# A change to a kernel

A Trainium2 kernel in raw Bass. Each change is traced through the code before it is run; then its result is given, and at the end why.

## The inputs

From the reference program:

~~~python
kernel_name = 'mk_prb_d2_jaxref_r4_923ec0'
~~~

The reference program's inputs, by name, type and shape:

~~~text
L0_attn_X: float32 [2, 1024, 512]
L0_attn_Wq: float32 [512, 512]
L0_attn_Wk: float32 [512, 512]
L0_attn_Wv: float32 [512, 512]
L0_attn_Wo: float32 [512, 512]
L0_ffn_w_gate: float32 [2048, 512]
L0_ffn_w_up: float32 [2048, 512]
L0_ffn_w_down: float32 [512, 2048]
L1_attn_Wq: float32 [512, 512]
L1_attn_Wk: float32 [512, 512]
L1_attn_Wv: float32 [512, 512]
L1_attn_Wo: float32 [512, 512]
L1_ffn_gate_w: float32 [1408, 512]
L1_ffn_up_w: float32 [1408, 512]
L1_ffn_down_w: float32 [512, 1408]
L1_ffn_gate_s: float32 [1408]
L1_ffn_up_s: float32 [1408]
L1_ffn_down_s: float32 [512]
~~~

## The kernel

This version passes the check below. Parts that the changes do not touch are left out, as marked.

~~~python
from contextlib import ExitStack
import concourse.bass as bass
from concourse import mybir
P = 128
B, T, D = 2, 1024, 512
H, DH = 16, 32
HG = P // DH
NG = H // HG
KC = D // P
RT = T // P
W = 512
NC = T // W
TPC = W // P
F0, F1 = 2048, 1408
CH = (F0 // P, F1 // P)
PAIRS = (2, 1)
EPS = 1e-5
SCALE = float(DH) ** -0.5
MASKED = -1e38
STACK = 3 * DH
SHIFT = STACK + 2
F32, F32R, BF16 = mybir.dt.float32, mybir.dt.float32r, mybir.dt.bfloat16
ALU = mybir.AluOpType
ACT = mybir.ActivationFunctionType
AX = mybir.AxisListType
NAT = [(qb, part, (min(qb + 1, TPC) if part == 0 else qb + 1 - TPC) * P)
       for qb in range(RT) for part in range(1 + (qb >= TPC))]
SETS = [(c, kb) for c in range(NC) for kb in range(TPC * (c + 1))]
GU_PARTS = 3
# ... lines 30 to 45 left out
def natural():
    return [[("nat", h, u)] for h in range(HG) for u in range(len(NAT))]
def weighted():
    st = [[[("st", 0, h) for h in two] for two in ((0, 1), (2, 3))]]
    for i in range(1, len(SETS) + 1):
        scores = [("st", i, h) for h in range(HG)] if i < len(SETS) else []
        now = [scores[:2] + [("pv", i - 1)], scores[2:] + [("sums", i - 1)]]
        c, kb = SETS[i - 1]
        if kb == TPC * (c + 1) - 1:
            now[-1].append(("heads", c))
        st.append(now)
    return st
def projections():
    proj = [[("proj", t)] for t in range(2 * NC)]
    proj[0].insert(0, ("v_slice", 1))
    proj[-1].append(("w", "A"))
    return proj
def output(c):
    out = [[("wo", c, i), ("add_wo", c, i)] for i in range(TPC)]
    if c == NC - 1:
        out[-1].append(("w", "O"))
    return out
def norms(layer, tiles, ahead=1):
    out = []
    for k, rt in enumerate(tiles):
        now = [("xn", layer, rt)] if k == 0 else []
        now += [("xn", layer, tiles[k + 1])] if k + 1 < len(tiles) else []
        out.append(now + [("norm", rt)])
    return out
FILL = {"turn0": (4, 26, 8, 7), "turn1": (3, 12, 4, 7), "tail0": (6, 26, 8, 14), "tail1": (6, 34, 8, 10)}
ENDS = ("prxprxxpsxpxxxwwww", "prxprxxpsxpxxxwwww")
SINGLES = {"turn0": (2, 2), "turn1": (2,), "tail0": (2, 2), "tail1": (2, 2, 1)}
def turn(layer, tail):
    name = ("turn", "tail")[tail] + str(layer)
    pieces = mlp(layer, SINGLES[name])
    a, b, c, d = FILL[name]
    e = len(pieces) - a - b - c - d
    take = iter(pieces)
    def some(k):
        return [next(take) for _ in range(k)]
    out = ([[("v_load", 1)]] if tail and layer == 0 else []) + some(a) + merged(natural(), some(b)) + some(c // 2) + [[("shift",)]] + some(c - c // 2)
    st = weighted()
    fill = some(2)
    out += st[0][:1] + fill[:1] + st[0][1:] + fill[1:] + [p for s in st[1:TPC + 1] for p in s]
    late = [p for s in st[TPC + 1:] for p in s]
    recip = [[("recip", 0, 0)], [("recip", 0, 1), ("scaled", 0)]]
    late = late[:1] + recip[:1] + late[1:2] + recip[1:] + late[2:6] + output(0) + late[6:]
    out += some(2) + merged(late, some(e - 4))
    if not tail:
        p = projections()
        kinds = {"p": iter(projections()), "x": iter(some(d)), "w": iter(output(1)),
                 "r": iter([[("recip", 1, 0)], [("recip", 1, 1)]]), "s": iter([[("scaled", 1)]])}
        end = [next(kinds[k]) for k in ENDS[layer]]
        out += [[s for s in piece if s[0] != "w"] for piece in end] + [[("w", k)] for k in "UDOA"]
        return [s for piece in out for s in piece]
    chain = [[("recip", 1, 0)], [("recip", 1, 1)], [("scaled", 1)]]
    rest = some(d)
    if layer == 0:
        chain += [[("stats", 1, 0), ("v_weights", 1)]]
        out += merged(chain, rest[:8])
        rest = rest[8:]
        out += merged(output(1) + norms(1, range(TPC)), rest)
    else:
        out += merged(chain, rest[:6]) + [[("store", 0)], [("x_next",)]] + merged(output(1), rest[6:]) + [[("store", 1)]]
    return [s for piece in out for s in piece]
def merged(a, b):
    out, k = [], 0
    for i, piece in enumerate(a):
        out.append(piece)
        while k < len(b) and (k + 1) * len(a) <= (i + 1) * len(b):
            out.append(b[k])
            k += 1
    return out + b[k:]
def opening(layer):
# ... lines 120 to 123 left out
    proj = [("proj", t) for t in range(2 * NC)]
    values = [("values", rt) for rt in range(RT)]
    later = norms(layer, range(TPC, RT))
    out += [("stats", layer, 1), proj[0]] + values[:2]
    for k in range(TPC):
        out += later[k] + values[k + 2:k + 3] * (k < 2)
    out += [("keep", 1)] * (layer == 0)
    out += [proj[1], values[4], proj[2], values[5], values[6], proj[3], values[7]]
    for k, x in enumerate(out):
        if x[0] == "values":
            out[k] = x + (max(0, sum(y[0] == "norm" and y[1] >= TPC for y in out[:k]) - max(0, x[1] + 1 - TPC)),)
    return out + [("w", "A"), ("v_slice", 0)]
ADDS = {
    "v_load": {"d_wv": 16},
    "v_weights": {"d_rope": 16, "v_wv": 1, "g_wv": 1},
    "stats": {"v_chain": 2 * TPC + 5, "v_var": 1, "a_std": 1},
    "keep": {"a_keep": 1},
    "x_next": {"d_x0": 16, "d_x1": 16},
    "xn": {"v_xn": 1},
    "norm": {"p_xt": 1, "a_xh": 1, "v_dfree": 1},
    "values": {"p_v": 1, "a_val": 1},
    "v_slice": {"d_v": 16},
    "proj": {"p_proj": 1, "v_pfree": 1, "v_chain": 2, "v_rope": 1, "a_rh": 1, "g_rl": 1},
    "nat": {"p_nat": 1, "v_max": 1},
    "shift": {"v_chain": 2, "v_m": 1, "p_shift": 1, "v_shift": 1, "d_shift": 32},
    "st": {"p_st": 1, "a_exp": 1},
    "pv": {},
    "sums": {"p_pv": 1},
    "heads": {"a_heads": 1},
# ... lines 153 to 156 left out
    "part": {},
    "gate": {"p_gate": 1, "a_tanh": 1},
    "up": {"p_up": 1},
    "gated": {"v_gate": 1, "v_h": 1, "a_hh": 1, "g_hl": 1},
    "down": {"p_down": 1},
    "add_down": {"v_dfree": 1},
    "w": {"v_hi": 1, "g_lo": 1},
    "store": {},
}
STACKS = 3 * 16
SLOTS = {"open0": "A0", "turn0": "G1 U0 D1 G0 U1 D0 O1 A0", "tail0": "G1 U0 D1 G0 U1 O0 D1",
         "open1": "A0", "turn1": "G1 U0 D1 O0 A1", "tail1": "G1 U0 D1 G0 U1 D0 G1 U0 O1 D0"}
SPLITS_OPEN = "ADOGU"
SEMS = sorted({x for a in ADDS.values() for x in a} | {"raw0", "g_ds", "raw1", "d_x0", "d_x1", "d_out"} | {f"d_stack{h}" for h in range(HG)})
CREDIT = {s: 0 if s[0] == "d" or s[:3] == "raw" else 1 for s in SEMS}
CREDIT.update(v_dfree=2, g_hl=2, d_out=16)
class Count:
    def __init__(self):
        self.n = dict(CREDIT)
        self.n["v_hi"] += len(SPLITS_OPEN)
        self.n["g_lo"] += len(SPLITS_OPEN)
        for s_ in ("raw0", "d_x0", "d_x1"):
            self.n[s_] += 16 if s_ == "raw0" else 0
        self.loops = []
        self.bases = {}
        self.split = 0
        self.d = 0
    def dk(self):
        self.d += 1
        return (self.d - 1) % 2
    def ready(self, kind):
        return self.base("g_lo") + self.w_ready[kind]
    def __call__(self, sem, k=0):
        return self.base(sem) + (self.n[sem] + k)
    def base(self, sem):
        if sem not in self.bases:
            v = 0
            for i, per in self.loops:
                v = i * per[sem] + v
            self.bases[sem] = self.eng.snap(v)
        return self.bases[sem]
    def did(self, step, region):
        for sem, k in ADDS[step[0]].items():
# ... lines 200 to 209 left out
def total(parts):
    c = Count()
    before = dict(c.n)
    for region, steps, times in parts:
        for _ in range(times):
            c.split = 0
            for s in steps:
                c.did(s, region)
    return {k: c.n[k] - before[k] for k in c.n}
REGIONS = []
for _l in (0, 1):
    REGIONS += [(f"open{_l}", opening(_l), 1), (f"turn{_l}", turn(_l, False), NG - 1), (f"tail{_l}", turn(_l, True), 1)]
LAYER = {region: int(region[-1]) for region, _, _ in REGIONS}
MLP_STEP = {"turn0": 2 * PAIRS[0], "turn1": 2 * PAIRS[1]}
# ... lines 224 to 228 left out
        for region, steps, times in REGIONS:
# ... lines 230 to 236 left out
    plan, scaled = {}, {}
    for i, (region, g, k, kind, slot, own) in enumerate(seq[:len(seq) // 2]):
# ... lines 239 to 248 left out
SIZES_OF = tuple(SINGLES[f"turn{_l}"] * (NG - 1) + SINGLES[f"tail{_l}"] for _l in (0, 1))
PLAN, SCALED = plan_loads()
def last_splits(region):
    names = [r for r, _, _ in REGIONS]
    i = names.index(region)
    ways = [[x for r in names[:i] for x in SLOTS[r].split()]]
    if i == 0:
        ways = [[x for r in names for x in SLOTS[r].split()]]
    if REGIONS[i][2] > 1:
        ways.append(ways[0] + SLOTS[region].split())
    ways = [list(SPLITS_OPEN) + w_ for w_ in ways]
    if i == 0:
        ways.append(list(SPLITS_OPEN))
    return {k: min([x[0] for x in reversed(w_)].index(k) for w_ in ways) for k in "AOGUD"}
PER_BATCH = total(REGIONS)
def two_layers(nc, x, wqk, wo, wv, wgate, wup, wdown, rope, scales, down_s, out):
    ctx = ExitStack()
    with ctx:
        def sb(name, shape, dt=F32):
            return ctx.enter_context(nc.sbuf_tensor(name, shape, dt))
        def bank(name):
            return ctx.enter_context(nc.psum_tensor(name, [P, W], F32))
        sem = {s: ctx.enter_context(nc.semaphore(s)) for s in SEMS}
        s_const = ctx.enter_context(nc.semaphore("s_const"))
        d_const = ctx.enter_context(nc.semaphore("d_const"))
        s_vconst = ctx.enter_context(nc.semaphore("s_vconst"))
# ... lines 275 to 278 left out
        raw = sb("raw", [P, 2, 2 * W])
        wqkh, wqkl = sb("wqkh", [P, 2, KC, P], F32R), sb("wqkl", [P, 2, KC, P], F32R)
        woh, wol = sb("woh", [P, D], F32R), sb("wol", [P, D], F32R)
        wgh, wgl = sb("wgh", [P, 2, KC, P], F32R), sb("wgl", [P, 2, KC, P], F32R)
        wuh, wul = sb("wuh", [P, 2, KC, P], F32R), sb("wul", [P, 2, KC, P], F32R)
        wdh, wdl = sb("wdh", [P, 2, D], F32R), sb("wdl", [P, 2, D], F32R)
        QS, KS = sb("QS", [P, HG, T], F32R), sb("KS", [P, HG, T], F32R)
        wvh = QS[:, 0:2, :].rearrange("p a (b n) -> p (a b) n", n=D)
        wvl = QS[:, 2:4, :].rearrange("p a (b n) -> p (a b) n", n=D)
        swapped = sb("swapped", [P, W])
        trig = sb("trig", [P, 2, T])
        wv_raw = trig[:, :, :].rearrange("p a (b n) -> p (a b) n", n=D)
        pr = sb("pr", [P, 8, W])
        flat_h = [pr[:, 2 * NC * k:2 * NC * k + NC, :].rearrange("p c n -> p (c n)") for k in range(2)]
        flat_l = [pr[:, 2 * NC * k + NC:2 * NC * (k + 1), :].rearrange("p c n -> p (c n)") for k in range(2)]
        xn = sb("xn", [P, 2, D])
        heads, denom = sb("heads", [P, W]), sb("denom", [P, W])
# ... lines 296 to 309 left out
        st = sb("st", [P, NC, 6, TPC])
        sc = sb("sc", [P, CH[1], 2])
        half_gs, both_s = sb("half_gs", [P, CH[1]]), sb("both_s", [P, CH[1]])
        S = [bank("S0"), bank("S1")]
        G, U = bank("G"), bank("U")
        Dk = [bank("D0"), bank("D1")]
        O, E = bank("O"), bank("E")
        NB = S + [O, E]
        SPLIT_TO = {"A": (wqkh, wqkl), "O": (woh, wol), "G": (wgh, wgl), "U": (wuh, wul), "D": (wdh, wdl)}
        SIZE = {"A": 2 * W, "O": W, "G": 2 * W, "U": 2 * W, "D": 2 * W}
        FREED_BY = {"A": "p_proj", "O": "p_wo", "G": "p_gate", "U": "p_up", "D": "p_down"}
        def flat(t):
            return t[:, :] if len(t.shape) == 2 else t[:, :, :].rearrange("p a b -> p (a b)") \
                if len(t.shape) == 3 else t[:, :, :, :].rearrange("p a b c -> p (a b c)")
        FIRST = {"A": raw[:, 0, :], "O": heads[:, :], "D": tt[:, :, :].rearrange("p a b -> p (a b)"),
                 "G": pr[:, 4:6, :].rearrange("p a b -> p (a b)"), "U": pr[:, 6:8, :].rearrange("p a b -> p (a b)")}
        d_first = {k: ctx.enter_context(nc.semaphore(f"d_first_{k}")) for k in SPLITS_OPEN[1:]}
        def load(sp, kind, at, dst, done):
            dst = dst[:, 0:SIZE[kind]]
            if kind in "AO":
                src = (wqk if kind == "A" else wo)[bass.ds(at, 1), :, :].rearrange("a p n -> p (a n)")
            else:
                src = {"G": wgate, "U": wup, "D": wdown}[kind][bass.ds(at, 2), :, :].rearrange("a p n -> p a n")
                dst = dst.rearrange("p (a n) -> p a n", a=2)
            sp.dma_start(dst, src).then_inc(sem[done] if done else d_first[kind], 16)
        def walk(eng, part):
            with eng.Fori(0, B) as b:
                n = Count()
                n.eng, n.b = eng, b
                n.loops.append((b, PER_BATCH))
                n.part = part
                for region, steps, times in REGIONS:
                    n.region, n.layer = region, LAYER[region]
                    n.split, n.d, n.turns = 0, 0, NG - 1 if region[:4] == "tail" else 0
                    n.turns_w = 0
                    n.w_ready = {k: n.n["g_lo"] - d for k, d in last_splits(region).items()}
                    n.bases = {}
                    if times == 1:
                        walk_steps(n, steps)
                        continue
                    start = dict(n.n)
                    with eng.Fori(0, times) as g:
                        per = total([(region, steps, 1)])
                        n.loops.append((g, per))
                        n.bases = {}
                        n.turns = n.turns_w = g
                        walk_steps(n, steps)
                        n.loops.pop()
                    for k in start:
                        n.n[k] = start[k] + times * (n.n[k] - start[k])
        def walk_steps(n, steps):
            for s in steps:
                if s[0] in n.part:
                    n.part[s[0]](n, *s[1:])
                n.did(s, n.region)
                if s[0] == "w":
                    n.w_ready[s[1]] = n.n["g_lo"]
        def chunk(n, j, fc):
            at = n.turns * (2 * PAIRS[1]) + (2 * j + fc)
            return bass.ds(at, 1)
        def proj_bank(n, t):
            return S[t % 2] if n.region[:4] == "open" else NB[t]
        block = ctx.enter_context(nc.Block())
        @block.sync
        def _(sp):
# ... lines 375 to 385 left out
            load(sp, "G", 2, raw[:, 1, :], "raw1")
            sp.wait_ge(sem["g_lo"], CREDIT["g_lo"] + 1)
            load(sp, "A", 1, raw[:, 0, :], "raw0")
            def v_load(n, layer):
                sp.wait_ge(sem["g_rl"], n("g_rl"))
                sp.dma_start(wv_raw, wv[layer].rearrange("p (c n) -> p c n", c=KC)).then_inc(sem["d_wv"], 16)
            def v_weights(n, layer):
                sp.wait_ge(sem["g_wv"], n("g_wv", 1))
                sp.dma_start(trig[:, :, :], rope[layer]).then_inc(sem["d_rope"], 16)
            def rows(dram, n, c):
                return dram[bass.ds(n.b, 1), c * W:(c + 1) * W, :].rearrange("a (t p) d -> p (a t) d", p=P)
            def x_next(n):
                sp.wait_ge(sem["d_v"], n("d_v"))
                for c in range(NC):
                    sp.dma_start(val[:, c * TPC:(c + 1) * TPC, :],
                                 x[bass.ds(n.b + 1, 1), c * W:(c + 1) * W, :].rearrange("a (t p) d -> p (a t) d", p=P)) \
                        .then_inc(sem[f"d_x{c}"], 16)
            def v_slice(n, ahead):
                sp.wait_ge(sem["p_pv"], n("p_pv"))
                sp.wait_ge(sem["a_val"], n("a_val"))
                sp.dma_start(vh[:, :, :], val[:, :, bass.ds((n.turns + ahead) * P, P)]).then_inc(sem["d_v"], 16)
            def proj(n, t):
                if t % NC < NC - 1:
                    return
                qk = t // NC
                flats = ((flat_h, flat_h, flat_l), (flat_h, flat_l, flat_h))[qk]
                sp.wait_ge(sem["g_rl"], n("g_rl", 1))
                if n.region[:4] == "open" and qk:
                    sp.wait_ge(sem["p_v"], n("p_v", 1))
                for h in range(HG):
                    for r, src in enumerate(flats):
                        sp.dma_start((KS, QS)[qk][r * DH:(r + 1) * DH, h, :].bitcast(F32),
                                     src[qk][h * DH:(h + 1) * DH, :]).then_inc(sem[f"d_stack{h}"], 16)
            def shift(n):
                sp.wait_ge(sem["v_shift"], n("v_shift", 1))
                for k in range(2):
                    sp.dma_start(QS[STACK + k:STACK + k + 1, :, :].rearrange("o h (q n) -> o (h q) n", n=P).bitcast(F32),
                                 mt[k * HG * RT:(k + 1) * HG * RT, :].bitcast(F32)).then_inc(sem["d_shift"], 16)
            def w(n, kind):
                slot, nxt, at = PLAN[n.region][n.split]
                sp.wait_ge(sem["g_lo"], n("g_lo", 1))
                load(sp, nxt, n.turns_w * (1 if nxt in "AO" else MLP_STEP.get(n.region, 0)) + at, raw[:, slot, :], f"raw{slot}")
            def store(n, c):
                sp.wait_ge(sem["v_dfree"], n("v_dfree"))
                sp.dma_start(rows(out, n, c), xres[:, c * TPC:(c + 1) * TPC, :]).then_inc(sem["d_out"], 16)
            walk(sp, dict(v_load=v_load, v_weights=v_weights, x_next=x_next, v_slice=v_slice, proj=proj, shift=shift, w=w, store=store))
            sp.wait_ge(sem["d_out"], CREDIT["d_out"] + 16 * NC * B)
            for k in range(2):
                sp.wait_ge(sem[f"raw{k}"], 16 * (k == 0) + B * PER_BATCH[f"raw{k}"] + 16)
            for c in range(NC):
                sp.wait_ge(sem[f"d_x{c}"], 16 * (B + 1))
        @block.scalar
        def _(act):
            def stats(n, layer, c):
                act.wait_ge(sem["v_var"], n("v_var", 1))
                act.activation(st[:, c, 1, :], st[:, c, 0, :], ACT.Sqrt).then_inc(sem["a_std"], 1)
            def keep(n, c):
                act.wait_ge(sem[f"d_x{c}"], n(f"d_x{c}", 16))
                act.wait_ge(sem["d_out"], n("d_out"))
                act.copy(xres[:, c * TPC:(c + 1) * TPC, :], val[:, c * TPC:(c + 1) * TPC, :]) \
                    .then_inc(sem["a_keep"], 1)
            def norm(n, rt):
                act.wait_ge(sem["p_xt"], n("p_xt", 1))
                act.copy(xh[:, :, rt * P:(rt + 1) * P], Dk[n.dk()][:, :].rearrange("p (c n) -> p c n", c=KC)) \
                    .then_inc(sem["a_xh"], 1)
            def values(n, rt, behind):
                act.wait_ge(sem["p_v"], n("p_v", 1))
                if n.layer == 0 and rt % TPC == 0:
                    act.wait_ge(sem["a_keep"], n("a_keep"))
                act.copy(val[:, rt, :], (O, E)[rt % 2][:, :]).then_inc(sem["a_val"], 1)
            def other_bank(n, *_):
                n.dk()
            def proj(n, t):
                act.wait_ge(sem["v_rope"], n("v_rope", 1))
                cols = slice((t % NC) * W, (t % NC + 1) * W)
                act.copy(flat_h[t // NC][:, cols].bitcast(F32R), flat_l[t // NC][:, cols]).then_inc(sem["a_rh"], 1)
            def st_(n, i, h):
                c, kb = SETS[i]
                skip = max(0, kb - TPC * c) * P
                act.wait_ge(sem["p_st"], n("p_st", 1))
                act.wait_ge(sem["p_pv"], n("p_pv"))
                act.activation(pr[:, (i * HG + h) % 8, skip:W], S[h % 2][:, skip:W], ACT.Exp, scale=SCALE) \
                    .then_inc(sem["a_exp"], 1)
            def heads_(n, c):
                act.wait_ge(sem["p_pv"], n("p_pv"))
                act.wait_ge(sem["g_al"], n("g_al"))
                act.copy(heads[:, :], O[:, :])
                act.copy(denom[:, :], E[:, :]).then_inc(sem["a_heads"], 1)
            def scaled(n, c):
                act.wait_ge(sem["v_heads"], n("v_heads", 1))
                act.wait_ge(sem["p_wo"], n("p_wo"))
                act.copy(ah[:, :], heads[:, :]).then_inc(sem["a_ah"], 1)
            def gate(n, j, blk, fc, nfc):
                act.wait_ge(sem["p_gate"], n("p_gate", 1))
                act.wait_ge(sem["g_hl"], n("g_hl", -1))
                par = (blk * nfc + fc) % 2
                act.activation(tt[:, par, :], G[:, :], ACT.Tanh,
                               scale=half_gs[:, chunk(n, j, fc)] if n.layer else 0.5).then_inc(sem["a_tanh"], 1)
            def gated(n, j, blk, fc, nfc):
                act.wait_ge(sem["v_h"], n("v_h", 1))
                act.wait_ge(sem["p_down"], n("p_down"))
                act.copy(hh[:, fc, :], tt[:, (blk * nfc + fc) % 2, :]).then_inc(sem["a_hh"], 1)
            act.wait_ge(s_vconst, 2)
            walk(act, dict(stats=stats, keep=keep, norm=norm, values=values, proj=proj, st=st_, heads=heads_, gate=gate,
                           gated=gated, scaled=scaled, down=other_bank, wo=other_bank))
        @block.gpsimd
        def _(pool):
            pool.wait_ge(d_const, 32)
            pool.memset(ident[:, :], 1.0).then_inc(s_const, 1)
            pool.memset(ident_b[:, :], 1.0).then_inc(s_const, 1)
            pool.memset(mask_q[:, :], 0.0).then_inc(s_const, 1)
            pool.memset(mask_k[:, :], 0.0).then_inc(s_const, 1)
            pool.wait_ge(s_const, 4)
            for t in (ident, ident_b):
                pool.affine_select(out=t[:, :], in_=t[:, :], pattern=[[1, P]], compare_op=ALU.is_equal, fill=0.0,
                                   base=0, channel_multiplier=-1).then_inc(s_const, 1)
            pool.affine_select(out=mask_q[:, :], in_=mask_q[:, :], pattern=[[-1, P]], compare_op=ALU.is_ge,
                               fill=MASKED, base=0, channel_multiplier=1).then_inc(s_const, 1)
            pool.affine_select(out=mask_k[:, :], in_=mask_k[:, :], pattern=[[1, P]], compare_op=ALU.is_ge,
                               fill=MASKED, base=0, channel_multiplier=-1).then_inc(s_const, 1)
            def low(kind, src):
                hi, lo = SPLIT_TO[kind]
                return pool.tensor_tensor(flat(lo), src[:, 0:SIZE[kind]], flat(hi).bitcast(F32), ALU.subtract)
            for i, kind in enumerate(SPLITS_OPEN):
                pool.wait_ge(sem["v_hi"], CREDIT["v_hi"] + i + 1)
                low(kind, FIRST[kind]).then_inc(sem["g_lo"], 1)
            def v_weights(n, layer):
                pool.wait_ge(sem["v_wv"], n("v_wv", 1))
                pool.tensor_tensor(wvl, wv_raw, wvh.bitcast(F32), ALU.subtract).then_inc(sem["g_wv"], 1)
            def w(n, kind):
                slot = PLAN[n.region][n.split][0]
                if SCALED[n.region, n.split]:
                    pool.wait_ge(sem[f"raw{slot}"], n(f"raw{slot}", 16))
                    for fc in range(2):
                        half = raw[:, slot, fc * D:(fc + 1) * D]
                        ins = pool.tensor_tensor(half, half, ds[:, :], ALU.mult)
                    ins.then_inc(sem["g_ds"], 1)
                pool.wait_ge(sem["v_hi"], n("v_hi", 1))
                low(kind, raw[:, slot, :]).then_inc(sem["g_lo"], 1)
            def gated(n, j, blk, fc, nfc):
                pool.wait_ge(sem["a_hh"], n("a_hh", 1))
                pool.tensor_tensor(hl[:, fc, :], tt[:, (blk * nfc + fc) % 2, :], hh[:, fc, :].bitcast(F32), ALU.subtract) \
                    .then_inc(sem["g_hl"], 1)
            def proj(n, t):
                pool.wait_ge(sem["a_rh"], n("a_rh", 1))
                cols = slice((t % NC) * W, (t % NC + 1) * W)
                lo = flat_l[t // NC][:, cols]
                pool.tensor_tensor(lo.bitcast(F32R), lo, flat_h[t // NC][:, cols], ALU.subtract).then_inc(sem["g_rl"], 1)
            def scaled(n, c):
                pool.wait_ge(sem["a_ah"], n("a_ah", 1))
                pool.tensor_tensor(al[:, :], heads[:, :], ah[:, :].bitcast(F32), ALU.subtract).then_inc(sem["g_al"], 1)
            walk(pool, dict(v_weights=v_weights, w=w, gated=gated, proj=proj, scaled=scaled))
        @block.vector
        def _(dve):
            def high(kind, src):
                return dve.tensor_copy(flat(SPLIT_TO[kind][0]), src[:, 0:SIZE[kind]])
            dve.memset(ones[:, :], 1.0)
            dve.memset(mp[:, :, :], -3e38)
            dve.memset(mm[:, :, :], 0.0)
            dve.memset(KS[STACK:P, :, :].bitcast(F32), 1.0)
            dve.wait_ge(d_const, 32)
            dve.tensor_scalar(half_gs[:, :], sc[:, :, 0], 0.5, None, ALU.mult).then_inc(s_vconst, 1)
            dve.wait_ge(s_vconst, 1)
            dve.tensor_tensor(both_s[:, :], half_gs[:, :], sc[:, :, 1], ALU.mult).then_inc(s_vconst, 1)
            dve.wait_ge(s_vconst, 2)
            for kind in SPLITS_OPEN:
                dve.wait_ge(sem["raw0"] if kind == "A" else d_first[kind], 16)
                high(kind, FIRST[kind]).then_inc(sem["v_hi"], 1)
            def linker(n):
                k = [0]
                def link(ins, ordered=True):
                    k[0] += 1
                    ins.then_inc(sem["v_chain"], 1)
                    if ordered:
                        dve.wait_ge(sem["v_chain"], n("v_chain", k[0]))
                return link
            def v_weights(n, layer):
                dve.wait_ge(sem["d_wv"], n("d_wv"))
                dve.wait_ge(sem["p_st"], n("p_st"))
                dve.tensor_copy(wvh, wv_raw).then_inc(sem["v_wv"], 1)
            def stats(n, layer, c):
                link = linker(n)
                if layer == 0:
# ... lines 569 to 576 left out
                for rt in tiles:
                    link(dve.bn_aggr(mv[:, rt, :], stat6[:, rt, :]), rt == tiles[-1])
                dve.tensor_scalar(t[:, 0, :], mv[:, tiles[0]:tiles[-1] + 1, 1], EPS, None, ALU.add).then_inc(sem["v_var"], 1)
                dve.wait_ge(sem["v_var"], n("v_var", 1))
                dve.wait_ge(sem["a_std"], n("a_std", 1))
# ... lines 582 to 585 left out
                link(dve.tensor_scalar(t[:, 5, :], t[:, 3, :], 2.0, None, ALU.mult))
            def xn_(n, layer, rt):
                dve.wait_ge(sem["p_xt"], n("p_xt", -1 if rt % TPC > 1 else 0))
                dve.tensor_scalar(xn[:, rt % 2, :], (xres if layer else val)[:, rt, :], mv[:, rt, 0:1],
                                  st[:, rt // TPC, 5, rt % TPC:rt % TPC + 1], ALU.subtract, ALU.mult).then_inc(sem["v_xn"], 1)
            def norm(n, rt):
                dve.wait_ge(sem["a_xh"], n("a_xh", 1))
                dve.tensor_tensor(xl[:, :, rt * P:(rt + 1) * P],
                                  Dk[n.dk()][:, :].rearrange("p (c n) -> p c n", c=KC),
                                  xh[:, :, rt * P:(rt + 1) * P].bitcast(F32), ALU.subtract) \
                    .then_inc(sem["v_dfree"], 1)
            def proj(n, t):
                cols = slice((t % NC) * W, (t % NC + 1) * W)
                turned = flat_l[t // NC][:, cols]
                if t == 0:
                    dve.wait_ge(sem["d_rope"], n("d_rope"))
                dve.wait_ge(sem["p_proj"], n("p_proj", 1))
                dve.wait_ge(sem["v_rope"], n("v_rope"))
                src = proj_bank(n, t)
                dve.tensor_tensor(turned, src[:, :], trig[:, 0, cols], ALU.mult).then_inc(sem["v_pfree"], 1)
                dve.stream_shuffle(swapped[:, :], src[:, :], [i ^ 1 for i in range(32)]) \
                    .then_inc(sem["v_chain"], 1)
                dve.wait_ge(sem["v_chain"], n("v_chain", 1))
                dve.tensor_tensor(swapped[:, :], swapped[:, :], trig[:, 1, cols], ALU.mult).then_inc(sem["v_chain"], 1)
                dve.wait_ge(sem["v_chain"], n("v_chain", 2))
                dve.wait_ge(sem["v_pfree"], n("v_pfree", 1))
                dve.tensor_tensor(turned, turned, swapped[:, :], ALU.add).then_inc(sem["v_rope"], 1)
            def nat(n, h, u):
                qb, part, w_ = NAT[u]
                dve.wait_ge(sem["p_nat"], n("p_nat", 1))
                dve.tensor_reduce(mp[:, h * RT + qb, part:part + 1], NB[(h * len(NAT) + u) % 4][:, 0:w_], AX.X, ALU.max) \
                    .then_inc(sem["v_max"], 1)
            def shift(n):
                link = linker(n)
                dve.wait_ge(sem["v_max"], n("v_max"))
                link(dve.tensor_reduce(mx[:, :], mp[:, :, :], AX.X, ALU.max))
                link(dve.tensor_scalar(mm[:, 0, :].bitcast(F32R), mx[:, :], -1.0, None, ALU.mult))
                dve.scalar_tensor_tensor(mm[:, 1, :], mx[:, :], -1.0, mm[:, 0, :], ALU.mult, ALU.subtract) \
                    .then_inc(sem["v_m"], 1)
                dve.wait_ge(sem["p_shift"], n("p_shift", 1))
                dve.tensor_copy(mt[:, :], E[0:2 * HG * RT, 0:P]).then_inc(sem["v_shift"], 1)
            def recip(n, c, k):
                dve.wait_ge(sem["a_heads"], n("a_heads"))
                half = slice(k * W // 2, (k + 1) * W // 2)
                dve.reciprocal(denom[:, half], denom[:, half]).then_inc(sem["v_recip"], 1)
            def scaled(n, c):
                dve.wait_ge(sem["v_recip"], n("v_recip"))
                dve.tensor_tensor(heads[:, :], heads[:, :], denom[:, :], ALU.mult).then_inc(sem["v_heads"], 1)
            def add(n, done, rt):
                dve.wait_ge(sem[done], n(done))
                dve.wait_ge(sem["v_dfree"], n("v_dfree"))
                d = Dk[n.dk()]
                dve.tensor_tensor(xres[:, rt, :], d[:, :], xres[:, rt, :], ALU.add).then_inc(sem["v_dfree"], 1)
            def add_wo(n, c, i):
                add(n, "p_wo", c * TPC + i)
            def add_down(n, j, blk, i, nfc):
                add(n, "p_down", blk * TPC + i)
            def gated(n, j, blk, fc, nfc):
                t = tt[:, (blk * nfc + fc) % 2, :]
                dve.wait_ge(sem["a_tanh"], n("a_tanh"))
                dve.scalar_tensor_tensor(t, t, 1.0, G[:, :], ALU.add, ALU.mult).then_inc(sem["v_gate"], 1)
                dve.wait_ge(sem["v_gate"], n("v_gate", 1))
                dve.wait_ge(sem["p_up"], n("p_up"))
                dve.scalar_tensor_tensor(t, t, both_s[:, chunk(n, j, fc)] if n.layer else 0.5, U[:, :],
                                         ALU.mult, ALU.mult).then_inc(sem["v_h"], 1)
            def w(n, kind):
                slot = PLAN[n.region][n.split][0]
                dve.wait_ge(sem[f"raw{slot}"], n(f"raw{slot}", 16))
                dve.wait_ge(sem[FREED_BY[kind]], n(FREED_BY[kind]))
                if SCALED[n.region, n.split]:
                    dve.wait_ge(sem["g_ds"], n("g_ds", 1))
                high(kind, raw[:, slot, :]).then_inc(sem["v_hi"], 1)
            walk(dve, dict(v_weights=v_weights, stats=stats, xn=xn_, norm=norm, proj=proj, nat=nat, shift=shift,
                           recip=recip, scaled=scaled, add_wo=add_wo, add_down=add_down, gated=gated, w=w))
        @block.tensor
        def _(pe):
            pe.wait_ge(s_const, 8)
            pe.wait_ge(s_vconst, 2)
            def three(dst, terms, k=0, parts=1):
                seq = [m for (ah_, al_), (bh, bl) in terms for m in ((ah_, bh), (ah_, bl), (al_, bh))]
                size = len(seq) // parts
                for i in range(k * size, (k + 1) * size):
                    a, b_ = seq[i]
                    ins = pe.matmul(dst, a, b_, start=i == 0, stop=i == len(seq) - 1)
                return ins
            def norm(n, rt):
                pe.wait_ge(sem["v_xn"], n("v_xn", -1 if rt % TPC < TPC - 1 else 0))
                pe.wait_ge(sem["v_dfree"], n("v_dfree", -1))
                d = Dk[n.dk()]
                for c in range(KC):
                    ins = pe.transpose(d[:, c * P:(c + 1) * P], xn[:, rt % 2, c * P:(c + 1) * P], ident[:, :])
                ins.then_inc(sem["p_xt"], 1)
            def values(n, rt, behind):
                if rt == 0:
                    pe.wait_ge(sem["g_wv"], n("g_wv"))
                pe.wait_ge(sem["v_dfree"], n("v_dfree", -behind))
                if rt < 2:
                    pe.wait_ge(sem["a_heads"], n("a_heads"))
                else:
                    pe.wait_ge(sem["a_val"], n("a_val", -1))
                rows = slice(rt * P, (rt + 1) * P)
                three((O, E)[rt % 2][:, :], [((xh[:, c, rows], xl[:, c, rows]), (wvh[:, c, :], wvl[:, c, :]))
                                             for c in range(KC)]).then_inc(sem["p_v"], 1)
            def proj(n, t):
                if t == 0:
                    pe.wait_ge(sem["g_lo"], n.ready("A"))
                if n.region[:4] == "open":
                    pe.wait_ge(sem["v_dfree"], n("v_dfree"))
                if t < 2:
                    pe.wait_ge(sem["a_exp"], n("a_exp"))
                else:
                    if n.region[:4] == "open":
                        pe.wait_ge(sem["v_rope"], n("v_rope", -1))
                    else:
                        pe.wait_ge(sem["a_heads"], n("a_heads"))
                cols = slice((t % NC) * W, (t % NC + 1) * W)
                qk = 1 - t // NC
                three(proj_bank(n, t)[:, :], [((wqkh[:, qk, c, :], wqkl[:, qk, c, :]), (xh[:, c, cols], xl[:, c, cols]))
                                       for c in range(KC)]).then_inc(sem["p_proj"], 1)
            def nat(n, h, u):
                if u == 0:
                    pe.wait_ge(sem[f"d_stack{h}"], n(f"d_stack{h}"))
                if h == 0 and u < 4:
                    pe.wait_ge(sem["a_heads"], n("a_heads"))
                    pe.wait_ge(sem["a_val"], n("a_val"))
                else:
                    pe.wait_ge(sem["v_max"], n("v_max", -3))
                qb, part, w_ = NAT[u]
                k0 = part * W
                diag = qb * P - k0
                s = NB[(h * len(NAT) + u) % 4]
                wide = max(w_, 2 * P)
                masked = diag == w_ - P
                ins = pe.matmul(s[:, 0:wide], QS[0:STACK, h, qb * P:(qb + 1) * P], KS[0:STACK, h, k0:k0 + wide],
                                start=True, stop=not masked)
                if masked:
                    ins = pe.matmul(s[:, diag:diag + P], ident_b[:, :], mask_q[:, :], start=False, stop=True)
                ins.then_inc(sem["p_nat"], 1)
            def shift(n):
                pe.wait_ge(sem["v_m"], n("v_m", 1))
                pe.transpose(E[:, 0:P], mm[:, :, :].rearrange("p a b -> p (a b)"), ident[:, :]) \
                    .then_inc(sem["p_shift"], 1)
            def st_(n, i, h):
                c, kb = SETS[i]
                if i == 0 and h == 0:
# ... lines 731 to 742 left out
            def pv(n, i):
                c, kb = SETS[i]
                skip = max(0, kb - TPC * c) * P
                if i == 0:
                    pe.wait_ge(sem["d_v"], n("d_v"))
                if kb == 0:
                    pe.wait_ge(sem["a_heads"], n("a_heads"))
                pe.wait_ge(sem["a_exp"], n("a_exp", -2 if i < len(SETS) - 1 else 0))
                for h in range(HG):
                    pe.matmul(O[h * DH:(h + 1) * DH, skip:W], vh[:, kb, h * DH:(h + 1) * DH],
                              pr[:, (i * HG + h) % 8, skip:W], start=kb == 0, stop=kb == TPC * (c + 1) - 1)
            def sums(n, i):
                c, kb = SETS[i]
                skip = max(0, kb - TPC * c) * P
                for h in range(HG):
                    ins = pe.matmul(E[h * DH:(h + 1) * DH, skip:W], ones[:, :], pr[:, (i * HG + h) % 8, skip:W],
                                    start=kb == 0, stop=kb == TPC * (c + 1) - 1)
                ins.then_inc(sem["p_pv"], 1)
            def wo_(n, c, i):
                if c == 0 and i == 0:
                    pe.wait_ge(sem["g_lo"], n.ready("O"))
                if i == 0:
                    pe.wait_ge(sem["g_al"], n("g_al"))
                pe.wait_ge(sem["v_dfree"], n("v_dfree", -1))
                rows = slice(i * P, (i + 1) * P)
                three(Dk[n.dk()][:, :], [((ah[:, rows], al[:, rows]), (woh[:, :], wol[:, :]))]) \
                    .then_inc(sem["p_wo"], 1)
            def gate_up(n, kind, j, blk, fc, k):
                wh, wl, dst, w_kind, free = {"gate": (wgh, wgl, G, "G", "v_gate"), "up": (wuh, wul, U, "U", "v_h")}[kind]
                if k == 0 and blk == 0 and fc == 0:
                    pe.wait_ge(sem["g_lo"], n.ready(w_kind))
                if k == 0:
                    pe.wait_ge(sem[free], n(free))
                cols = slice(blk * W, (blk + 1) * W)
                return three(dst[:, :], [((wh[:, fc, c, :], wl[:, fc, c, :]), (xh[:, c, cols], xl[:, c, cols]))
                                         for c in range(KC)], k, GU_PARTS)
            def gate(n, j, blk, fc, nfc):
                gate_up(n, "gate", j, blk, fc, GU_PARTS - 1).then_inc(sem["p_gate"], 1)
            def up(n, j, blk, fc, nfc):
                gate_up(n, "up", j, blk, fc, GU_PARTS - 1).then_inc(sem["p_up"], 1)
            def down(n, j, blk, i, nfc):
                if blk == 0 and i == 0:
                    pe.wait_ge(sem["g_lo"], n.ready("D"))
                if i == 0:
                    pe.wait_ge(sem["g_hl"], n("g_hl"))
                pe.wait_ge(sem["v_dfree"], n("v_dfree", -1))
                three(Dk[n.dk()][:, :], [((hh[:, fc, i * P:(i + 1) * P], hl[:, fc, i * P:(i + 1) * P]),
                                          (wdh[:, fc, :], wdl[:, fc, :])) for fc in range(nfc)]) \
                    .then_inc(sem["p_down"], 1)
            walk(pe, dict(norm=norm, values=values, proj=proj, nat=nat, shift=shift, st=st_, pv=pv, sums=sums, wo=wo_,
                          gate=gate, up=up, part=gate_up, down=down))
def chunks(w):
    return w.reshape(-1, P, KC, P).transpose(0, 3, 2, 1)
def pairs_apart(w):
    return w.reshape(H, 2, DH // 2, D).transpose(0, 2, 1, 3).reshape(D, D)
def kernel(**inputs):
# ... lines 799 to 804 left out
    wo = np.concatenate([a[f"L{i}_attn_Wo"].T.reshape(NG, P, D) for i in range(2)])
# ... lines 806 to 809 left out
    wqk, wo = (np.concatenate([w, w[:2]]) for w in (wqk, wo))
# ... lines 811 to 829 left out
    args = [nc.dram_tensor(k, v.shape, mybir.dt.from_np(v.dtype), kind="ExternalInput").ap()
            for k, v in arrays.items()]
    args.append(nc.dram_tensor("out_dram", (B, T, D), F32, kind="ExternalOutput").ap())
# ... lines 833 to 835 left out
~~~

## The check

Each version is built for the chip and then run in the instruction-level simulator with its race detector on. The run must end, and the outputs must be finite and agree with the reference within bounds. A version can fail by a data race, a semaphore race, a deadlock, NaN or inf, wrong values, a read of memory that it has not written, or a refusal by the build. The simulator fills memory that was never written with NaN and refuses most reads of bytes that still belong to an earlier tile.

## Change 1, to the kernel above

~~~diff
--- before.py
+++ after.py
@@ -56,7 +56,8 @@
         st.append(now)
     return st
 def projections():
-    proj = [[("proj", t)] for t in range(2 * NC)]
+    proj = [[("proj", t)] + [("turn", t - 1)] * (t > 0) for t in range(2 * NC)]
+    proj[-1].append(("turn", 2 * NC - 1))
     proj[0].insert(0, ("v_slice", 1))
     proj[-1].append(("w", "A"))
     return proj
@@ -72,8 +73,8 @@
         now += [("xn", layer, tiles[k + 1])] if k + 1 < len(tiles) else []
         out.append(now + [("norm", rt)])
     return out
-FILL = {"turn0": (4, 26, 8, 7), "turn1": (3, 12, 4, 7), "tail0": (6, 26, 8, 14), "tail1": (6, 34, 8, 10)}
-ENDS = ("prxprxxpsxpxxxwwww", "prxprxxpsxpxxxwwww")
+FILL = {"turn0": (6, 26, 8, 4), "turn1": (4, 14, 4, 4), "tail0": (6, 26, 8, 14), "tail1": (6, 34, 8, 10)}
+ENDS = ("prprxpsxpxxDwwwwAO", "prprxpsxpxxDwwwwAO")
 SINGLES = {"turn0": (2, 2), "turn1": (2,), "tail0": (2, 2), "tail1": (2, 2, 1)}
 def turn(layer, tail):
     name = ("turn", "tail")[tail] + str(layer)
@@ -95,8 +96,8 @@
         p = projections()
         kinds = {"p": iter(projections()), "x": iter(some(d)), "w": iter(output(1)),
                  "r": iter([[("recip", 1, 0)], [("recip", 1, 1)]]), "s": iter([[("scaled", 1)]])}
-        end = [next(kinds[k]) for k in ENDS[layer]]
-        out += [[s for s in piece if s[0] != "w"] for piece in end] + [[("w", k)] for k in "UDOA"]
+        end = [next(kinds[k]) if k in kinds else [("split", k)] for k in ENDS[layer]]
+        out += [[("w", s[1]) if s[0] == "split" else s for s in piece if s[0] != "w"] for piece in end]
         return [s for piece in out for s in piece]
     chain = [[("recip", 1, 0)], [("recip", 1, 1)], [("scaled", 1)]]
     rest = some(d)
@@ -128,7 +129,7 @@
     for k in range(TPC):
         out += later[k] + values[k + 2:k + 3] * (k < 2)
     out += [("keep", 1)] * (layer == 0)
-    out += [proj[1], values[4], proj[2], values[5], values[6], proj[3], values[7]]
+    out += [("turn", 0), proj[1], values[4], ("turn", 1), proj[2], values[5], values[6], ("turn", 2), proj[3], values[7], ("turn", 3)]
     for k, x in enumerate(out):
         if x[0] == "values":
             out[k] = x + (max(0, sum(y[0] == "norm" and y[1] >= TPC for y in out[:k]) - max(0, x[1] + 1 - TPC)),)
@@ -143,7 +144,8 @@
     "norm": {"p_xt": 1, "a_xh": 1, "v_dfree": 1},
     "values": {"p_v": 1, "a_val": 1},
     "v_slice": {"d_v": 16},
-    "proj": {"p_proj": 1, "v_pfree": 1, "v_chain": 2, "v_rope": 1, "a_rh": 1, "g_rl": 1},
+    "proj": {"p_proj": 1, "v_cos": 1, "v_swap": 1, "g_sin": 1},
+    "turn": {"v_rope": 1, "a_rh": 1, "g_rl": 1},
     "nat": {"p_nat": 1, "v_max": 1},
     "shift": {"v_chain": 2, "v_m": 1, "p_shift": 1, "v_shift": 1, "d_shift": 32},
     "st": {"p_st": 1, "a_exp": 1},
@@ -160,12 +162,12 @@
     "gated": {"v_gate": 1, "v_h": 1, "a_hh": 1, "g_hl": 1},
     "down": {"p_down": 1},
     "add_down": {"v_dfree": 1},
-    "w": {"v_hi": 1, "g_lo": 1},
+    "w": {"a_hi": 1, "g_lo": 1},
     "store": {},
 }
 STACKS = 3 * 16
-SLOTS = {"open0": "A0", "turn0": "G1 U0 D1 G0 U1 D0 O1 A0", "tail0": "G1 U0 D1 G0 U1 O0 D1",
-         "open1": "A0", "turn1": "G1 U0 D1 O0 A1", "tail1": "G1 U0 D1 G0 U1 D0 G1 U0 O1 D0"}
+SLOTS = {"open0": "A0", "turn0": "G1 U0 D1 G0 U1 D0 A1 O0", "tail0": "G1 U0 D1 G0 U1 O0 D1",
+         "open1": "A0", "turn1": "G1 U0 D1 A0 O1", "tail1": "G1 U0 D1 G0 U1 D0 G1 U0 O1 D0"}
 SPLITS_OPEN = "ADOGU"
 SEMS = sorted({x for a in ADDS.values() for x in a} | {"raw0", "g_ds", "raw1", "d_x0", "d_x1", "d_out"} | {f"d_stack{h}" for h in range(HG)})
 CREDIT = {s: 0 if s[0] == "d" or s[:3] == "raw" else 1 for s in SEMS}
@@ -173,7 +175,7 @@
 class Count:
     def __init__(self):
         self.n = dict(CREDIT)
-        self.n["v_hi"] += len(SPLITS_OPEN)
+        self.n["a_hi"] += len(SPLITS_OPEN)
         self.n["g_lo"] += len(SPLITS_OPEN)
         for s_ in ("raw0", "d_x0", "d_x1"):
             self.n[s_] += 16 if s_ == "raw0" else 0
@@ -285,7 +287,7 @@
         QS, KS = sb("QS", [P, HG, T], F32R), sb("KS", [P, HG, T], F32R)
         wvh = QS[:, 0:2, :].rearrange("p a (b n) -> p (a b) n", n=D)
         wvl = QS[:, 2:4, :].rearrange("p a (b n) -> p (a b) n", n=D)
-        swapped = sb("swapped", [P, W])
+        swapped = sb("swapped", [P, 2, W])
         trig = sb("trig", [P, 2, T])
         wv_raw = trig[:, :, :].rearrange("p a (b n) -> p (a b) n", n=D)
         pr = sb("pr", [P, 8, W])
@@ -404,14 +406,14 @@
                 sp.wait_ge(sem["p_pv"], n("p_pv"))
                 sp.wait_ge(sem["a_val"], n("a_val"))
                 sp.dma_start(vh[:, :, :], val[:, :, bass.ds((n.turns + ahead) * P, P)]).then_inc(sem["d_v"], 16)
-            def proj(n, t):
+            def turn_(n, t):
                 if t % NC < NC - 1:
                     return
                 qk = t // NC
                 flats = ((flat_h, flat_h, flat_l), (flat_h, flat_l, flat_h))[qk]
                 sp.wait_ge(sem["g_rl"], n("g_rl", 1))
                 if n.region[:4] == "open" and qk:
-                    sp.wait_ge(sem["p_v"], n("p_v", 1))
+                    sp.wait_ge(sem["p_v"], n("p_v"))
                 for h in range(HG):
                     for r, src in enumerate(flats):
                         sp.dma_start((KS, QS)[qk][r * DH:(r + 1) * DH, h, :].bitcast(F32),
@@ -428,7 +430,7 @@
             def store(n, c):
                 sp.wait_ge(sem["v_dfree"], n("v_dfree"))
                 sp.dma_start(rows(out, n, c), xres[:, c * TPC:(c + 1) * TPC, :]).then_inc(sem["d_out"], 16)
-            walk(sp, dict(v_load=v_load, v_weights=v_weights, x_next=x_next, v_slice=v_slice, proj=proj, shift=shift, w=w, store=store))
+            walk(sp, dict(v_load=v_load, v_weights=v_weights, x_next=x_next, v_slice=v_slice, turn=turn_, shift=shift, w=w, store=store))
             sp.wait_ge(sem["d_out"], CREDIT["d_out"] + 16 * NC * B)
             for k in range(2):
                 sp.wait_ge(sem[f"raw{k}"], 16 * (k == 0) + B * PER_BATCH[f"raw{k}"] + 16)
@@ -455,7 +457,7 @@
                 act.copy(val[:, rt, :], (O, E)[rt % 2][:, :]).then_inc(sem["a_val"], 1)
             def other_bank(n, *_):
                 n.dk()
-            def proj(n, t):
+            def turn_(n, t):
                 act.wait_ge(sem["v_rope"], n("v_rope", 1))
                 cols = slice((t % NC) * W, (t % NC + 1) * W)
                 act.copy(flat_h[t // NC][:, cols].bitcast(F32R), flat_l[t // NC][:, cols]).then_inc(sem["a_rh"], 1)
@@ -485,9 +487,21 @@
                 act.wait_ge(sem["v_h"], n("v_h", 1))
                 act.wait_ge(sem["p_down"], n("p_down"))
                 act.copy(hh[:, fc, :], tt[:, (blk * nfc + fc) % 2, :]).then_inc(sem["a_hh"], 1)
+            def high(kind, src):
+                return act.copy(flat(SPLIT_TO[kind][0]), src[:, 0:SIZE[kind]])
+            def w(n, kind):
+                slot = PLAN[n.region][n.split][0]
+                act.wait_ge(sem[f"raw{slot}"], n(f"raw{slot}", 16))
+                act.wait_ge(sem[FREED_BY[kind]], n(FREED_BY[kind]))
+                if SCALED[n.region, n.split]:
+                    act.wait_ge(sem["g_ds"], n("g_ds", 1))
+                high(kind, raw[:, slot, :]).then_inc(sem["a_hi"], 1)
+            for kind in SPLITS_OPEN:
+                act.wait_ge(sem["raw0"] if kind == "A" else d_first[kind], 16)
+                high(kind, FIRST[kind]).then_inc(sem["a_hi"], 1)
             act.wait_ge(s_vconst, 2)
-            walk(act, dict(stats=stats, keep=keep, norm=norm, values=values, proj=proj, st=st_, heads=heads_, gate=gate,
-                           gated=gated, scaled=scaled, down=other_bank, wo=other_bank))
+            walk(act, dict(stats=stats, keep=keep, norm=norm, values=values, turn=turn_, st=st_, heads=heads_, gate=gate,
+                           gated=gated, scaled=scaled, down=other_bank, wo=other_bank, w=w))
         @block.gpsimd
         def _(pool):
             pool.wait_ge(d_const, 32)
@@ -507,7 +521,7 @@
                 hi, lo = SPLIT_TO[kind]
                 return pool.tensor_tensor(flat(lo), src[:, 0:SIZE[kind]], flat(hi).bitcast(F32), ALU.subtract)
             for i, kind in enumerate(SPLITS_OPEN):
-                pool.wait_ge(sem["v_hi"], CREDIT["v_hi"] + i + 1)
+                pool.wait_ge(sem["a_hi"], CREDIT["a_hi"] + i + 1)
                 low(kind, FIRST[kind]).then_inc(sem["g_lo"], 1)
             def v_weights(n, layer):
                 pool.wait_ge(sem["v_wv"], n("v_wv", 1))
@@ -520,13 +534,17 @@
                         half = raw[:, slot, fc * D:(fc + 1) * D]
                         ins = pool.tensor_tensor(half, half, ds[:, :], ALU.mult)
                     ins.then_inc(sem["g_ds"], 1)
-                pool.wait_ge(sem["v_hi"], n("v_hi", 1))
+                pool.wait_ge(sem["a_hi"], n("a_hi", 1))
                 low(kind, raw[:, slot, :]).then_inc(sem["g_lo"], 1)
             def gated(n, j, blk, fc, nfc):
                 pool.wait_ge(sem["a_hh"], n("a_hh", 1))
                 pool.tensor_tensor(hl[:, fc, :], tt[:, (blk * nfc + fc) % 2, :], hh[:, fc, :].bitcast(F32), ALU.subtract) \
                     .then_inc(sem["g_hl"], 1)
             def proj(n, t):
+                pool.wait_ge(sem["v_swap"], n("v_swap", 1))
+                sw = swapped[:, t % 2, :]
+                pool.tensor_tensor(sw, sw, trig[:, 1, (t % NC) * W:(t % NC + 1) * W], ALU.mult).then_inc(sem["g_sin"], 1)
+            def turn_(n, t):
                 pool.wait_ge(sem["a_rh"], n("a_rh", 1))
                 cols = slice((t % NC) * W, (t % NC + 1) * W)
                 lo = flat_l[t // NC][:, cols]
@@ -534,11 +552,9 @@
             def scaled(n, c):
                 pool.wait_ge(sem["a_ah"], n("a_ah", 1))
                 pool.tensor_tensor(al[:, :], heads[:, :], ah[:, :].bitcast(F32), ALU.subtract).then_inc(sem["g_al"], 1)
-            walk(pool, dict(v_weights=v_weights, w=w, gated=gated, proj=proj, scaled=scaled))
+            walk(pool, dict(v_weights=v_weights, w=w, gated=gated, proj=proj, turn=turn_, scaled=scaled))
         @block.vector
         def _(dve):
-            def high(kind, src):
-                return dve.tensor_copy(flat(SPLIT_TO[kind][0]), src[:, 0:SIZE[kind]])
             dve.memset(ones[:, :], 1.0)
             dve.memset(mp[:, :, :], -3e38)
             dve.memset(mm[:, :, :], 0.0)
@@ -548,9 +564,6 @@
             dve.wait_ge(s_vconst, 1)
             dve.tensor_tensor(both_s[:, :], half_gs[:, :], sc[:, :, 1], ALU.mult).then_inc(s_vconst, 1)
             dve.wait_ge(s_vconst, 2)
-            for kind in SPLITS_OPEN:
-                dve.wait_ge(sem["raw0"] if kind == "A" else d_first[kind], 16)
-                high(kind, FIRST[kind]).then_inc(sem["v_hi"], 1)
             def linker(n):
                 k = [0]
                 def link(ins, ordered=True):
@@ -596,20 +609,16 @@
                     .then_inc(sem["v_dfree"], 1)
             def proj(n, t):
                 cols = slice((t % NC) * W, (t % NC + 1) * W)
-                turned = flat_l[t // NC][:, cols]
                 if t == 0:
                     dve.wait_ge(sem["d_rope"], n("d_rope"))
                 dve.wait_ge(sem["p_proj"], n("p_proj", 1))
-                dve.wait_ge(sem["v_rope"], n("v_rope"))
                 src = proj_bank(n, t)
-                dve.tensor_tensor(turned, src[:, :], trig[:, 0, cols], ALU.mult).then_inc(sem["v_pfree"], 1)
-                dve.stream_shuffle(swapped[:, :], src[:, :], [i ^ 1 for i in range(32)]) \
-                    .then_inc(sem["v_chain"], 1)
-                dve.wait_ge(sem["v_chain"], n("v_chain", 1))
-                dve.tensor_tensor(swapped[:, :], swapped[:, :], trig[:, 1, cols], ALU.mult).then_inc(sem["v_chain"], 1)
-                dve.wait_ge(sem["v_chain"], n("v_chain", 2))
-                dve.wait_ge(sem["v_pfree"], n("v_pfree", 1))
-                dve.tensor_tensor(turned, turned, swapped[:, :], ALU.add).then_inc(sem["v_rope"], 1)
+                dve.stream_shuffle(swapped[:, t % 2, :], src[:, :], [i ^ 1 for i in range(32)]).then_inc(sem["v_swap"], 1)
+                dve.tensor_tensor(flat_l[t // NC][:, cols], src[:, :], trig[:, 0, cols], ALU.mult).then_inc(sem["v_cos"], 1)
+            def turn_(n, t):
+                turned = flat_l[t // NC][:, (t % NC) * W:(t % NC + 1) * W]
+                dve.wait_ge(sem["g_sin"], n("g_sin", -1 if n.region[:4] == "turn" and t < 2 * NC - 1 else 0))
+                dve.tensor_tensor(turned, turned, swapped[:, t % 2, :], ALU.add).then_inc(sem["v_rope"], 1)
             def nat(n, h, u):
                 qb, part, w_ = NAT[u]
                 dve.wait_ge(sem["p_nat"], n("p_nat", 1))
@@ -648,15 +657,8 @@
                 dve.wait_ge(sem["p_up"], n("p_up"))
                 dve.scalar_tensor_tensor(t, t, both_s[:, chunk(n, j, fc)] if n.layer else 0.5, U[:, :],
                                          ALU.mult, ALU.mult).then_inc(sem["v_h"], 1)
-            def w(n, kind):
-                slot = PLAN[n.region][n.split][0]
-                dve.wait_ge(sem[f"raw{slot}"], n(f"raw{slot}", 16))
-                dve.wait_ge(sem[FREED_BY[kind]], n(FREED_BY[kind]))
-                if SCALED[n.region, n.split]:
-                    dve.wait_ge(sem["g_ds"], n("g_ds", 1))
-                high(kind, raw[:, slot, :]).then_inc(sem["v_hi"], 1)
-            walk(dve, dict(v_weights=v_weights, stats=stats, xn=xn_, norm=norm, proj=proj, nat=nat, shift=shift,
-                           recip=recip, scaled=scaled, add_wo=add_wo, add_down=add_down, gated=gated, w=w))
+            walk(dve, dict(v_weights=v_weights, stats=stats, xn=xn_, norm=norm, proj=proj, turn=turn_, nat=nat, shift=shift,
+                           recip=recip, scaled=scaled, add_wo=add_wo, add_down=add_down, gated=gated))
         @block.tensor
         def _(pe):
             pe.wait_ge(s_const, 8)
@@ -695,7 +697,7 @@
                     pe.wait_ge(sem["a_exp"], n("a_exp"))
                 else:
                     if n.region[:4] == "open":
-                        pe.wait_ge(sem["v_rope"], n("v_rope", -1))
+                        pe.wait_ge(sem["v_cos"], n("v_cos", -1))
                     else:
                         pe.wait_ge(sem["a_heads"], n("a_heads"))
                 cols = slice((t % NC) * W, (t % NC + 1) * W)
~~~

### Trace

1. The diff, in order.
 - `projections`: adds a `turn` step after each `proj`, lagging by one. The last piece holds proj 3, turn 2, turn 3.
 - `FILL`, `ENDS`: the turn regions are refilled. The `w` splits now come from letters D, A, O in `ENDS`.
 - `turn`: `end` is built with `("split", k)` pieces.
 - `opening`: `turn` steps are placed between `proj` and `values`.
 - `ADDS`: `proj` adds `p_proj`, `v_cos`, `v_swap`, `g_sin`. `turn` adds `v_rope`, `a_rh`, `g_rl`. `v_pfree` goes. `w` uses `a_hi`.
 - `SLOTS`: A comes before O.
 - `Count`: `a_hi` credit replaces `v_hi`.
 - `swapped` becomes `[P, 2, W]`.
 - SP: `proj` becomes `turn_`, with `p_v` offset 0.
 - ACT: `proj` becomes `turn_`, and it gains `high` and `w`.
 - Pool: waits on `a_hi`; new `proj` does the sine product; `turn_` does the low part.
 - DVE: `high` and `w` leave. `proj` is shuffle plus cosine product; `turn_` is the add.
 - PE: the open region waits on `v_cos`.

2. `projections` and `ENDS`. For turn0 the letters `prprxpsxpxxDwwwwAO` give proj 0, recip, proj 1 + turn 0, recip, x, proj 2 + turn 1, scaled, x, proj 3 + turn 2 + turn 3, then x, x, D, the output, A, O. Four x letters match the fourth `FILL` value 4. There are four p, two r, one s and four w. `w` steps inside pieces are stripped and re-emitted for D, A and O. The U split is expected earlier, from unstripped pieces; `mlp` and `plan_loads` are left out (in whole or part), so this is not settled here. `SLOTS` ends "D0 A1 O0", which agrees with the letters.

3. `swapped`: 512 × 4 = 2048 more bytes per partition. The total cannot be formed from the printed lines.

4. Splits on ACT. `act.copy(flat(...), src)` is SBUF to SBUF, legal for the engine. It waits on raw, on `FREED_BY` and, if scaled, on `g_ds`; then `a_hi` releases Pool's `low`. The opening waits `CREDIT["a_hi"] + i + 1` match five increments in `SPLITS_OPEN` order. The waits moved along with the block, so this closes.

5. Can PE overwrite a bank that DVE still reads? In the open region `proj` t=2 uses S0 again and waits `n("v_cos", -1)`. With credit 1 and two projs done this is 3 − 1 = 2, the cosine product of t=0. The shuffle of t=0 is ahead of it in DVE's FIFO, so both reads are over. In the turn region the four banks are NB[0..3], and the next `nat` at h=0, u=0 waits for `d_stack0`, which follows `g_rl`, `a_rh`, `v_rope` and so every bank read. Both hold.

6. Pool's sine product. It reads `swapped[:, t % 2, :]` after `v_swap` reaches `n("v_swap", 1)`, which the shuffle raises. It reads `trig[:, 1, ...]`; DVE waits for `d_rope` at t=0 ahead of that shuffle, so rope has landed. The later `v_load` into `trig` waits for `g_rl`, raised by Pool after its sine products. All operands are SBUF, legal for Pool. Ordered.

7. Does the add see its sine half? In the turn region at turn 0, projs 0 and 1 are counted: `n("g_sin", -1)` = 1 + 2 − 1 = 2, sine 0. At turn 2, four are counted: 5 − 1 = 4, sine 2. At turn 3, offset 0 gives 5, sine 3. In the open region turn 1 has two projs counted, offset 0, giving 3: sine 1. The `swapped` operand is ordered correctly.

8. Does the add see its cosine half? The removed code had `dve.wait_ge(sem["v_pfree"], n("v_pfree", 1))` between the write of `turned` and the add. The new `proj` issues the shuffle (raises `v_swap`), then the cosine product into `flat_l[t // NC][:, cols]` (raises `v_cos`). `turn_` waits only for `g_sin`, then reads the same `flat_l` columns.
 Opening, t=1: the order is `proj[1], values[4], ("turn", 1)`. DVE has no `values` or `keep` handler, so its stream is shuffle 1, cosine 1, wait `g_sin` ≥ 3, add 1. The chain behind that value is shuffle 1 → `v_swap` → Pool sine 1 → `g_sin`. Shuffle 1 is ahead of cosine 1, so its completion says nothing about cosine 1. The only waiter on `v_cos` is PE in the open region: `proj` 2 and 3, whose `p_proj` DVE consumes only after add 1 in its stream.
 Thus the write of pr columns W to 2W of `flat_l[0]` by cosine 1 and their read by add 1 have no semaphore between them.

9. Could same-engine order close step 8? The Trainium skill's VectorE page warns that the DRAIN does not make a same-engine read-after-write safe, and that a semaphore or an intervening DVE op is needed. In the opening no DVE op stands between cosine 1 and add 1. The kernel's other DVE chains (`v_gate`, `v_recip`, `v_max`, `link`) all carry such a wait. Pool's sine usually outlasts the cosine, but that is timing, not order. Opening t=2 and t=3 repeat the pattern: proj 2 then turn 2, with no DVE op between. The finding stands.

10. In the turn region cosine 0 is followed by recip, shuffle 1 and cosine 1 before add 0, while cosine 3 has add 2 between it and add 3. An intervening op helps the chip there, yet no wait names `v_cos` either.

11. WAR on `swapped`: add 0 reads half 0, later shuffle 2 writes it. The old `v_rope` wait is gone. In the open region turn 1's `g_sin` wait comes through shuffle 1, queued after add 0, so FIFO completion covers it. In the turn region the wait depends on the filler between.

12. SP `turn_`: in the open region the Q stacks overwrite QS, which holds `wvh` and `wvl`. Turn 3 follows `values[7]`, already counted, so `n("p_v")` covers all eight values. Sound.

13. Weighing: semaphore counts, bank reuse and the split move agree with their producers, and no cycle shows in the printed lines. The fault is the lost wait between the cosine product and the add on DVE, certain to be unordered on every schedule and first met in `open0` at t=1. The forecast is a data race on `flat_l`, reported by the race detector before any value comparison.

Verdict before the run: it fails with a data race (chance of passing: 14 in 100).

### Result

The version failed with a data race.

~~~text
RaceCondition: Single-core race (core 0)
READ(pr) without proper synchronization with prior op WRITE(pr) which is DVE instruction #58, but this READ is only synchronized with DVE instructions through #57.
Prior Instruction I-6860 : DVE TensorTensor out=[dt.float32@pr_set+1536:[[4096, 128], [1, 512]]] in=[dt.float32@S1_set:[[512, 128], [1, 512]], dt.float32@trig_set+512:[[2048, 128], [1, 512]]] op=AluOpType.mult  update:S[v_cos]++1
Current Instruction I-6866 : DVE TensorTensor wait:S[g_sin]>=R[DVE_tmp_6863] out=[dt.float32@pr_set+1536:[[4096, 128], [1, 512]]] in=[dt.float32@pr_set+1536:[[4096, 128], [1, 512]], dt.float32@swapped_set+512:[[1024, 128], [1, 512]]] op=AluOpType.add  update:S[v_rope]++1
~~~

## Trying a fix

Step 8 found this: I-6860 is cosine 1 (v_cos, DVE #58), I-6866 is add 1, and g_sin reaches back only to shuffle 1, #57. The add needs a v_cos wait. Step 11 names the other lost wait, v_rope, between an add and the shuffle reusing its half of swapped.

~~~diff
--- before.py
+++ after.py
@@ -614,9 +614,12 @@
                 dve.wait_ge(sem["p_proj"], n("p_proj", 1))
                 src = proj_bank(n, t)
+                dve.wait_ge(sem["v_rope"], n("v_rope"))
                 dve.stream_shuffle(swapped[:, t % 2, :], src[:, :], [i ^ 1 for i in range(32)]).then_inc(sem["v_swap"], 1)
                 dve.tensor_tensor(flat_l[t // NC][:, cols], src[:, :], trig[:, 0, cols], ALU.mult).then_inc(sem["v_cos"], 1)
             def turn_(n, t):
                 turned = flat_l[t // NC][:, (t % NC) * W:(t % NC + 1) * W]
-                dve.wait_ge(sem["g_sin"], n("g_sin", -1 if n.region[:4] == "turn" and t < 2 * NC - 1 else 0))
+                behind = -1 if n.region[:4] == "turn" and t < 2 * NC - 1 else 0
+                dve.wait_ge(sem["v_cos"], n("v_cos", behind))
+                dve.wait_ge(sem["g_sin"], n("g_sin", behind))
                 dve.tensor_tensor(turned, turned, swapped[:, t % 2, :], ALU.add).then_inc(sem["v_rope"], 1)
             def nat(n, h, u):
~~~

Each `proj` adds one to both v_cos and g_sin, so one offset selects the matching cosine and sine in every region. The v_rope wait asks only for adds already issued on DVE, so neither wait can deadlock: both producers stand earlier in the same queue. No count or space changes. What remains is a second fault that the early stop hid, perhaps in the refilled turn regions or the moved splits, whose planning is partly left out. Chance of passing: 83 in 100.

The patched version passed the check.

The run confirms that the `v_cos` wait, at the same offset as `g_sin`, clears the reported race and that no second fault shows; it was not run on a chip. The patch cures the fault and keeps the split between DVE and Pool. The added `v_rope` wait was not tested alone, so its need is unproven; it makes each shuffle wait for every add issued before it, not only for the add that read its half of `swapped`.

## Why change 1 failed

The rule is that a wait on another engine's semaphore proves finished only the instructions that raised it and what was ordered before them. For `g_sin` that reaches DVE's shuffle through `v_swap`, and not the cosine product issued after the shuffle. Before the change, the `v_pfree` wait protected the read of the cosine half; it went with the removed block.

The rule against relying on queue order comes from the message and the Trainium skill's VectorE page. That page measured consecutive ops; here Pool's product lies between, so harm on a chip is unclear and not run.

The trace in hindsight. The forecast of the trace was right. Steps 8 and 9 decided it and hold: step 8 found the instruction that `g_sin` does not reach, and step 9 refused queue order as a substitute. In the first opening `g_sin` is 3 for `turn` 1, and `v_cos` is 2 for PE at t=2, as the trace says. The numbers 2, 4 and 5 that step 7 gives for turns 0, 2 and 3 in the turn region leave out the four `proj` steps of the opening, which stay counted: in the first pass of `turn0` the waits are for 6, 8 and 9. They still select sines 0, 2 and 3 of that pass, so the conclusion of step 7 holds.

Step 2 left the U split open on left-out lines. Step 11 left the reuse of `swapped` in the turn region open. The result does not settle whether the missing wait was a fault there, but the patched version waits for `v_rope` in `proj` before the shuffle, so shuffle 2 follows add 0. The `v_cos` wait that step 10 rightly found absent in the turn region is also present in the patched version.

To carry over. When a same-engine chain is split so that another engine's semaphore releases its last step, check which instruction that semaphore proves finished: a write issued after that one still needs a wait that covers it, or an explicit drain, before it is read.
